# A change to a kernel

A Trainium2 kernel in raw Bass. Each change is traced through the code before it is run; then its result is given, and at the end why.

## The inputs

From the reference program:

~~~python
kernel_name = 'mk_conv_seq_d1_conv_nchw256_r4_8aa79f'
~~~

The reference program's inputs, by name, type and shape:

~~~text
x: float32 [16, 64, 16, 16]
L0_conv_norm1_g: float32 [64]
L0_conv_norm1_b: float32 [64]
L0_conv_in_w: float32 [192, 64]
L0_conv_in_b: float32 [192]
L0_conv_out_w: float32 [64, 64]
L0_conv_out_b: float32 [64]
L0_conv_proj_w: float32 [64, 64]
L0_conv_proj_b: float32 [64]
L0_conv_norm2_g: float32 [64]
L0_conv_norm2_b: float32 [64]
L0_conv_fc1_w: float32 [256, 64]
L0_conv_fc1_b: float32 [256]
L0_conv_fc2_w: float32 [64, 256]
L0_conv_fc2_b: float32 [64]
~~~

## The kernel

This version passes the check below. Parts that the changes do not touch are left out, as marked.

~~~python
from contextlib import ExitStack
import numpy as np
import concourse.bass as bass
from concourse import mybir
F32 = mybir.dt.float32
F32R = mybir.dt.float32r
ALU = mybir.AluOpType
ACT = mybir.ActivationFunctionType
AX = mybir.AxisListType
B, C, HH, WW = 16, 64, 16, 16
WIN, SHIFT = 8, 4
HEADS = 8
D = C // HEADS
HIDDEN = 4 * C
EPS = 1e-6
P = 128
TOK = HH * WW
TILES = B // 2
L = WIN * WIN
BLK = TOK // P
GRP = BLK * 2
SLOTS = 4
RG = SLOTS * D
M2 = HIDDEN // P
STEP = 2 * TOK
STEPS = TILES // 2
ALL = TILES * TOK
QB = 3
VB = 4
NV = 10
B1, BQK, QS, BV, OUTB, PROJB, B2, FC2B, FC1B = 0, 1, 2, 3, 4, 5, 6, 7, 8
E_VEC = P
E_SEL = E_VEC + NV
E_SPREAD = E_SEL + 8
E_ONES = E_SPREAD + 16
E_ROW = E_ONES + 2
E_G1 = E_ROW + 2
E_IN = E_G1 + 2
EARLY = E_IN + 3 * C
LATE = HIDDEN + M2 * C + 2 * P + C
def swin_block_kernel(nc, x_tok_d, x_ch_d, early_d, late_d, out_d):
    ctx = ExitStack()
    with ctx:
        def sb(name, shape, dtype=F32):
            return ctx.enter_context(nc.sbuf_tensor(name, shape, dtype))
        def bank(name, n=1):
            return ctx.enter_context(nc.psum_tensor(name, [P, n, 512], F32))
        def sem(name):
            return ctx.enter_context(nc.semaphore(name))
        x_tok = sb("x_tok", [P, ALL])
        x_ch = sb("x_ch", [P, ALL])
        early = sb("early", [P, EARLY])
        late = sb("late", [P, LATE])
        ident = early[:, 0:P]
        vec = early[:, E_VEC:E_VEC + NV]
        sel8 = early[:, E_SEL:E_SEL + 8]
        spread16 = early[:, E_SPREAD:E_SPREAD + 16]
        ones2 = early[:, E_ONES:E_ONES + 2]
        row_mask = early[:, E_ROW:E_ROW + 2]
        g1 = early[:, E_G1:E_G1 + 1]
        g2 = early[:, E_G1 + 1:E_G1 + 2]
        w_in_t = early[:, E_IN:EARLY]
# ... lines 63 to 77 left out
        minus_sel = sb("minus_sel", [P, 4, 2, L], F32R)
        zeros = sb("zeros", [P, P])
# ... lines 80 to 86 left out
        qk = sb("qk", [P, QB, 2, TOK])
        masked = sb("masked", [P, QB, SLOTS, 2, TOK])
# ... lines 89 to 96 left out
        attn = sb("attn", [P, TOK])
        y_all = sb("y_all", [P, ALL])
        y_sq = sb("y_sq", [P, TOK])
        y_mean = sb("y_mean", [P, BLK, 2])
        y_msq = sb("y_msq", [P, BLK, 2])
        y_var = sb("y_var", [P, BLK, 2])
        rstd2 = sb("rstd2", [P, BLK, 2])
        z_all = sb("z_all", [P, ALL])
# ... lines 105 to 108 left out
        ps_m = bank("ps_m", 2)
        ps_u = bank("ps_u")
        ps_o = bank("ps_o")
        ps_h = [ps_s, ps_m]
        early_loaded = sem("early_loaded")
# ... lines 114 to 118 left out
        masked_zeroed = [sem(f"masked_zeroed{i}") for i in range(QB)]
# ... lines 120 to 126 left out
        minus_sel_made = sem("minus_sel_made")
# ... lines 128 to 139 left out
        qkv_projected = sem("qkv_projected")
        qk_copied = sem("qk_copied")
        v_copied = sem("v_copied")
        k_masked = [sem(f"k_masked{i}") for i in range(QB)]
        q_masked = [sem(f"q_masked{i}") for i in range(QB)]
        scores_done = sem("scores_done")
        max_found = sem("max_found")
# ... lines 147 to 151 left out
        sums_transposed = sem("sums_transposed")
# ... lines 153 to 156 left out
        y_done = sem("y_done")
        y_squared = sem("y_squared")
        y_summed = sem("y_summed")
        y_mean_done = sem("y_mean_done")
        y_msq_done = sem("y_msq_done")
        y_var_done = sem("y_var_done")
        y_rstd_done = sem("y_rstd_done")
        y_rstd_spread = sem("y_rstd_spread")
        z_done = sem("z_done")
        fc1_done = sem("fc1_done")
# ... lines 167 to 171 left out
        XTOK = [(0, 1), (1, 2), (2, 4), (4, 8)]
        def xtok_load(k):
            return next(i for i, (a, b) in enumerate(XTOK) if a <= k < b)
        def tile_ok(k):
            return 0 <= k < TILES
        def tokens(k):
            return slice(k * TOK, (k + 1) * TOK)
        block = ctx.enter_context(nc.Block())
        @block.sync
        def _(sp):
            def mask_heads(k):
                b = k % QB
                sp.wait_ge(qk_copied, k + 1)
                if k < QB:
                    sp.wait_ge(masked_zeroed[k], 1)
                else:
                    sp.wait_ge(scores_shifted, 2 * (k - QB) + 2)
                for dst, src, done in ((0, C, k_masked[b]), (C, 0, q_masked[b])):
                    for g in range(2):
                        for h in range(SLOTS):
                            r = RG * g + D * h
                            sp.dma_start(masked[dst + r:dst + r + D, b, h],
                                         qk[src + r:src + r + D, b]).then_inc(done, 16)
            for i, (a, b) in enumerate(XTOK[:2]):
                sp.dma_start(x_tok[:, a * TOK:b * TOK], x_tok_d[:, a * TOK:b * TOK]).then_inc(xtok_loaded[i], 16)
            for k in range(TILES):
                mask_heads(k)
            for s in range(STEPS):
                sp.wait_ge(result_done, s + 1)
                sp.dma_start(out_d[:, s * STEP:(s + 1) * STEP], result[:, s % 2]).then_inc(stored[s], 16)
            for s in range(STEPS):
                sp.wait_ge(stored[s], 16)
        @block.tensor
        def _(pe):
            def warm_up(products):
                for _ in range(products):
                    nc.tensor.matmul(ps_t[:, 0, 0:P], zeros[:], zeros[:], start=True, stop=True)
            def x_transpose(k):
                pe.wait_ge(x_scaled, k + 1)
                if k >= 1:
                    pe.wait_ge(v_copied, 2 * k)
                for n in range(BLK):
                    ins = nc.tensor.transpose(ps_m[:, 0, n * P:(n + 1) * P],
                                              xhat[:, k % 2, n * P:(n + 1) * P], ident)
                ins.then_inc(x_transposed, 1)
            def project_qkv(k):
                pe.wait_ge(xn_copied, k + 1)
                for w in range(2):
                    r = slice(C * w, C * w + C)
                    for s in range(2):
                        nc.tensor.matmul(ps_m[C * s:C * s + C, w, 0:TOK], w_qkv[r, C * s:C * s + C], xn[r, k % 2, :],
                                         start=True, stop=True, tile_position=(C * w, C * s))
                for n in range(BLK):
                    for w in range(2):
                        r = slice(C * w, C * w + C)
                        for u in range(2):
                            t = slice((2 * n + u) * L, (2 * n + u + 1) * L)
                            ins = nc.tensor.matmul(ps_m[C * u:C * u + C, w, TOK + n * C:TOK + (n + 1) * C],
                                                   xn[r, k % 2, t], w_qkv[r, 2 * C:3 * C],
                                                   start=True, stop=True, tile_position=(C * w, C * u))
                ins.then_inc(qkv_projected, 1)
            def score_unit(ps, base, stationary, k, w, n, g, u):
                b = k % QB
# ... lines 235 to 237 left out
                                        masked[r:r + RG, b, :, w, t], start=(n == 0), stop=True,
                                        skip_group_check=True, tile_position=(r, L * u))
            def scores_ready(k, w):
                if w == 0:
                    pe.wait_ge(k_masked[k % QB], 128 * (k // QB) + 128)
                if k + w >= 1:
                    pe.wait_ge(max_found, 2 * k + w)
            def scores_t_ready(k, w):
                if w == 0:
                    pe.wait_ge(q_masked[k % QB], 128 * (k // QB) + 128)
                if k + w >= 1:
                    pe.wait_ge(probs_done, 2 * k + w)
            def scores(k, w):
                scores_ready(k, w)
                for n in range(BLK):
                    for g in range(2):
                        for u in range(2):
                            ins = score_unit(ps_s, 0, qk, k, w, n, g, u)
                ins.then_inc(scores_done, 1)
            def scores_both(k, w, j):
                scores_ready(k, w)
# ... lines 259 to 283 left out
            def weigh_values(k, w):
                pe.wait_ge(probs_done, 2 * k + w + 1)
                if w == 0:
                    pe.wait_ge(v_copied, 2 * k + 2)
                    if k >= 1:
                        pe.wait_ge(sums_transposed, k)
                    if k == 0:
                        pe.wait_ge(vz_set, 2)
                u5 = ps_u[:].rearrange("q o (w n e g i) -> q (o w) n e g i", w=2, n=BLK, e=2, g=2)
                for g in range(2):
                    for n in range(BLK):
                        for h in range(SLOTS):
                            c = ((g * BLK + n) * SLOTS + h) * L
                            ins = nc.tensor.matmul(u5[32 * h:32 * h + 32, w, n, :, g, :],
                                                   vz[:, k % VB, w, n, SLOTS * g + h, :], probs[:, w, c:c + L],
                                                   start=True, stop=True, tile_position=(0, 32 * h))
                ins.then_inc(values_weighed, 1)
            def project_out(k):
                pe.wait_ge(attn_done, k + 1)
                if k == 0:
                    pe.wait_ge(late_weights_made, 6)
                if k >= 1:
                    pe.wait_ge(z_done, k)
                o4 = ps_o[:, 0, 0:TOK].rearrange("q (n u i) -> q n u i", n=BLK, u=2)
                for u in range(2):
                    for w in range(2):
                        ins = nc.tensor.matmul(o4[C * w:C * w + C, :, u, :], w_out[:, u, :], attn[:, w * P:(w + 1) * P],
                                               start=True, stop=True, tile_position=(0, C * w))
                ins.then_inc(out_projected, 1)
            def y_sum(k):
                pe.wait_ge(y_done, k + 1)
                pe.wait_ge(y_squared, k + 1)
                for n in range(BLK):
                    c = k * TOK + n * P
                    nc.tensor.matmul(ps_o[:, 0, 4 * n:4 * n + 2], y_all[:, c:c + P], ones2, start=True, stop=True)
                    ins = nc.tensor.matmul(ps_o[:, 0, 4 * n + 2:4 * n + 4], y_sq[:, n * P:(n + 1) * P], ones2,
                                           start=True, stop=True)
                ins.then_inc(y_summed, 1)
            def y_spread(k):
                pe.wait_ge(y_rstd_done, k + 1)
                for n in range(BLK):
                    for w in range(2):
                        ins = nc.tensor.matmul(ps_o[C * w:C * w + C, 0, n * P:(n + 1) * P],
                                               rstd2[:, n, w:w + 1].to_broadcast([P, C]), ident,
                                               start=True, stop=True, tile_position=(0, C * w))
                ins.then_inc(y_rstd_spread, 1)
            def fc1(s, m):
                pe.wait_ge(z_done, 2 * s + 2)
                if s == 0:
                    pe.wait_ge(w_fc1_made, 1)
                if s >= 1:
                    pe.wait_ge(gelu_done, 2 * (s - 1) + m + 1)
                for w in range(2):
                    r = slice(C * w, C * w + C)
                    ins = nc.tensor.matmul(ps_h[m][:, w, :], w_fc1[r, m * P:(m + 1) * P],
                                           z_all[r, s * STEP:(s + 1) * STEP],
                                           start=True, stop=True, tile_position=(C * w, 0))
                ins.then_inc(fc1_done, 1)
            def fc2(s):
                pe.wait_ge(gelu_done, 2 * s + 2)
                if s >= 2:
                    pe.wait_ge(result_done, s - 1)
                for m in range(M2):
                    for w in range(2):
                        ins = nc.tensor.matmul(ps_t[C * w:C * w + C, s % 2, :], w_fc2_t[:, m * C:(m + 1) * C],
                                               hidden[:, s % 2, m, w, :], start=(m == 0), stop=(m == M2 - 1),
                                               tile_position=(0, C * w))
                ins.then_inc(fc2_done, 1)
# ... lines 352 to 362 left out
            def fc1_mean():
                pe.wait_ge(w_fc1_scaled, 1)
                nc.tensor.matmul(ps_o[:, 0, TOK:2 * TOK], mean_w[:], w_fc1_s[0:C, :],
                                 start=True, stop=True).then_inc(w_fc1_mean_done, 1)
            def bias_of_v():
                pe.wait_ge(late_weights_made, 5)
                for w in range(2):
                    ins = nc.tensor.matmul(ps_o[C * w:C * w + C, 0, C + 4:C + 5], w_out[:, 0, :], b_v[:],
                                           start=True, stop=True)
                ins.then_inc(late_products_done, 1)
            def slot(t):
                more = tile_ok(t + 1)
                if more:
                    scores_both(t + 1, 0, t)
                else:
                    scores_t(t, 0)
                shift_scores(t, 0)
                if tile_ok(t - 2):
                    y_sum(t - 2)
                if tile_ok(t + 2):
                    project_qkv(t + 2)
                if tile_ok(t - 1):
                    weigh_values(t - 1, 1)
                if more:
                    scores_both(t + 1, 1, t)
                else:
                    scores_t(t, 1)
                shift_scores(t, 1)
                if t == 0:
                    fc1_mean()
                    bias_of_v()
                if tile_ok(t + 3):
                    x_transpose(t + 3)
                if tile_ok(t - 2):
                    y_spread(t - 2)
                weigh_values(t, 0)
                if tile_ok(t - 1):
                    project_out(t - 1)
            pe.wait_ge(zeros_set, 1)
            warm_up(6)
            pe.wait_ge(early_loaded, 16)
            nc.tensor.matmul(ps_o[:, 0, 0:1], w_in_t[0:C, 0:2 * C], vec[0:C, B1:B1 + 1],
                             start=True, stop=True).then_inc(bias_product_done, 1)
            pe.wait_ge(mean_w_set, 1)
            pe.wait_ge(w_in_scaled, 1)
            nc.tensor.matmul(ps_u[:, 0, 0:3 * C], mean_w[:], w_scaled[0:C, :],
                             start=True, stop=True).then_inc(w_in_mean_done, 1)
            warm_up(4)
            x_transpose(0)
            warm_up(2)
            pe.wait_ge(w_qkv_made, 1)
            project_qkv(0)
            x_transpose(1)
            project_qkv(1)
            pe.wait_ge(b_qk_made, 1)
            late_products()
            warm_up(4)
            scores(0, 0)
            x_transpose(2)
            scores(0, 1)
            for t in range(TILES):
                slot(t)
            weigh_values(TILES - 1, 1)
            y_sum(TILES - 2)
            fc1(0, 0)
            fc1(0, 1)
            y_spread(TILES - 2)
            project_out(TILES - 1)
            fc1(1, 0)
            y_sum(TILES - 1)
            fc1(1, 1)
            fc2(0)
            y_spread(TILES - 1)
            fc1(2, 0)
            fc1(2, 1)
            fc2(1)
            fc1(3, 0)
            fc1(3, 1)
            fc2(2)
            fc2(3)
        @block.vector
        def _(dve):
            def groups(ap):
                return ap.rearrange("q (n c) -> q n c", n=GRP)
            def ln1_stats(k):
                b = k % 2
                dve.wait_ge(xtok_loaded[xtok_load(k)], 16)
                if k >= 2:
                    dve.wait_ge(x_var_done, k - 1)
                for n in range(GRP):
                    c = k * TOK + n * C
                    nc.vector.bn_stats(stats1[:, b, n, :], x_tok[:, c:c + C]).then_inc(x_stats_done, 1)
                dve.wait_ge(x_stats_done, GRP * k + GRP)
                for n in range(GRP):
                    ins = nc.vector.bn_aggr(mv1[:, b, n, :], stats1[:, b, n, :])
                ins.then_inc(x_moments_done, 1)
            def find_max(k, w):
                dve.wait_ge(scores_done, 2 * k + w + 1)
                if k >= 1:
                    dve.wait_ge(max_transposed, k)
                nc.vector.tensor_reduce(row_max[:, 16 * w:16 * w + 16],
                                        ps_s[:].rearrange("q g (h j) -> q (g h) j", j=L),
                                        axis=AX.X, op=ALU.max).then_inc(max_found, 1)
            def transpose_max(k):
                dve.wait_ge(max_found, 2 * k + 2)
                if k >= 1:
                    dve.wait_ge(max_spread, k)
                nc.vector.transpose(max_t[:], row_max[:]).then_inc(max_transposed, 1)
            def normalise(k):
                dve.wait_ge(values_weighed, 2 * k + 2)
                if k >= 1:
                    dve.wait_ge(attn_scaled, k)
                nc.vector.transpose(sums[:].rearrange("q n r -> q (n r)"), ps_u[:, 0, :]).then_inc(sums_transposed, 1)
                dve.wait_ge(sums_transposed, k + 1)
                nc.vector.reciprocal(recip[:], sums[:, :, 2 * D:2 * D + 2]).then_inc(recip_done, 1)
                dve.wait_ge(recip_done, k + 1)
                if k >= 1:
                    dve.wait_ge(attn_done, k)
                nc.vector.tensor_tensor(attn_tok[:].rearrange("q n (u d) -> q n u d", u=2),
                                        sums[:, :, 0:2 * D].rearrange("q n (u d) -> q n u d", u=2),
                                        recip[:].unsqueeze(3).to_broadcast([P, 16, 2, D]),
                                        op=ALU.mult).then_inc(attn_scaled, 1)
                dve.wait_ge(attn_scaled, k + 1)
                if k >= 1:
                    dve.wait_ge(out_projected, k)
                nc.vector.transpose(attn[:], attn_tok[:].rearrange("q n e -> q (n e)")).then_inc(attn_done, 1)
            def residual(k):
                dve.wait_ge(out_projected, k + 1)
                if k == 0:
                    dve.wait_ge(xch_loaded, 16)
                    dve.wait_ge(late_weights_made, 6)
                nc.vector.scalar_tensor_tensor(y_all[:, tokens(k)], ps_o[:, 0, 0:TOK], b_out[:, 0:1], x_ch[:, tokens(k)],
                                               op0=ALU.add, op1=ALU.add).then_inc(y_done, 1)
            def ln2_var(k):
                dve.wait_ge(y_summed, k + 1)
                if k >= 1:
                    dve.wait_ge(y_var_done, k)
                o = ps_o[:, 0, 0:8].rearrange("q (n s w) -> q n s w", n=BLK, s=2)
                nc.vector.tensor_copy(y_mean[:], o[:, :, 0, :]).then_inc(y_mean_done, 1)
                dve.wait_ge(y_mean_done, k + 1)
                nc.vector.tensor_tensor(y_msq[:], y_mean[:], o[:, :, 0, :], op=ALU.mult).then_inc(y_msq_done, 1)
                dve.wait_ge(y_msq_done, k + 1)
                if k >= 1:
                    dve.wait_ge(y_rstd_done, k)
                nc.vector.scalar_tensor_tensor(y_var[:], o[:, :, 1, :], EPS, y_msq[:],
                                               op0=ALU.add, op1=ALU.subtract).then_inc(y_var_done, 1)
            def ln2_scale(k):
                dve.wait_ge(y_rstd_spread, k + 1)
                nc.vector.tensor_tensor(z_all[:, tokens(k)], y_all[:, tokens(k)], ps_o[:, 0, 0:TOK],
                                        op=ALU.mult).then_inc(z_done, 1)
            def late_weights():
                dve.wait_ge(late_products_done, 1)
                for u in range(2):
                    nc.vector.tensor_scalar(w_out[:, u, :], ps_o[:, 0, 0:C], row_mask[:, u:u + 1], None,
                                            op0=ALU.mult).then_inc(late_weights_made, 1)
                nc.vector.tensor_tensor(b_fc1[:], ps_o[:, 0, C + 1:C + 1 + M2], vec[:, FC1B:FC1B + M2],
                                        op=ALU.add).then_inc(late_weights_made, 1)
                nc.vector.tensor_tensor(b_out[:], ps_o[:, 0, C:C + 1], vec[:, PROJB:PROJB + 1],
                                        op=ALU.add).then_inc(late_weights_made, 1)
                nc.vector.tensor_tensor(b_v[:], ps_o[:, 0, C + 3:C + 4], vec[:, BV:BV + 1],
                                        op=ALU.add).then_inc(late_weights_made, 1)
                nc.vector.tensor_scalar(w_fc1_s[:], w_fc1_t, g2, None, op0=ALU.mult).then_inc(w_fc1_scaled, 1)
            def late_bias():
                dve.wait_ge(late_weights_made, 5)
# ... lines 527 to 545 left out
            def slot(t):
                if tile_ok(t + 1):
                    find_max(t + 1, 0)
                if tile_ok(t - 2):
                    ln2_var(t - 2)
                if tile_ok(t - 1):
                    normalise(t - 1)
                if tile_ok(t + 1):
                    find_max(t + 1, 1)
                    transpose_max(t + 1)
                if t == 0:
                    late_bias()
                if tile_ok(t - 2):
                    ln2_scale(t - 2)
                if tile_ok(t + 4):
                    ln1_stats(t + 4)
                if tile_ok(t - 1):
                    residual(t - 1)
            nc.vector.memset(zeros[:], 0.0).then_inc(zeros_set, 1)
            nc.vector.memset(mean_w[:], 1.0 / C).then_inc(mean_w_set, 1)
            nc.vector.memset(masked[:, 0].rearrange("q h w t -> q (h w t)"), 0.0).then_inc(masked_zeroed[0], 1)
            ln1_stats(0)
            dve.wait_ge(early_loaded, 16)
            nc.vector.tensor_scalar(w_scaled[:, 0:C], w_in_t[:, 0:C], g1, float(D) ** -0.5,
                                    op0=ALU.mult, op1=ALU.mult)
            nc.vector.tensor_scalar(w_scaled[:, C:3 * C], w_in_t[:, C:3 * C], g1, None,
                                    op0=ALU.mult).then_inc(w_in_scaled, 1)
            dve.wait_ge(bias_product_done, 1)
            nc.vector.tensor_scalar(b_qk[:], ps_o[:, 0, 0:1], vec[:, BQK:BQK + 1], vec[:, QS:QS + 1],
                                    op0=ALU.add, op1=ALU.mult).then_inc(b_qk_made, 1)
            dve.wait_ge(w_in_mean_done, 1)
            dve.wait_ge(w_in_scaled, 1)
            nc.vector.tensor_tensor(w_qkv[:], w_scaled[:], ps_u[:, 0, 0:3 * C], op=ALU.subtract).then_inc(w_qkv_made, 1)
            ln1_stats(1)
            nc.vector.tensor_copy(minus_sel[:].rearrange("q a u j -> q (a u) j"),
                                  sel8.unsqueeze(2).to_broadcast([P, 8, L])).then_inc(minus_sel_made, 1)
            ln1_stats(2)
            nc.vector.memset(masked[:, 2].rearrange("q h w t -> q (h w t)"), 0.0).then_inc(masked_zeroed[2], 1)
            ln1_stats(3)
            late_weights()
            find_max(0, 0)
            find_max(0, 1)
            transpose_max(0)
            set_ones()
            for t in range(TILES):
                slot(t)
            ln2_var(TILES - 2)
            normalise(TILES - 1)
# ... lines 594 to 602 left out
        def _(act):
            def copy_xn(k):
                act.wait_ge(x_transposed, k + 1)
                if k >= 2:
                    act.wait_ge(qkv_projected, k - 1)
                nc.scalar.activation(xn[:, k % 2, :], ps_m[:, 0, 0:TOK], ACT.Copy).then_inc(xn_copied, 1)
            def copy_qk(k):
                act.wait_ge(qkv_projected, k + 1)
                if k == 0:
                    act.wait_ge(b_qk_made, 1)
                if k >= QB:
                    act.wait_ge(scores_shifted, 2 * (k - QB) + 2)
                nc.scalar.activation(qk[:, k % QB], ps_m[:, :, 0:TOK], ACT.Identity,
                                     bias=b_qk[:, 0:1]).then_inc(qk_copied, 1)
            def copy_v(k):
                if k < VB:
                    act.wait_ge(vz_zeroed, k + 1)
                if k >= VB:
                    act.wait_ge(values_weighed, 2 * (k - VB) + 2)
                for u in range(2):
                    r = slice(L * u, L * u + L)
                    nc.scalar.activation(
                        vz[r, k % VB, :, :, :, D * u:D * u + D].rearrange("q w n h d -> q w (n h) d"),
                        ps_m[r, :, TOK:TOK + P].rearrange("q w (m d) -> q w m d", d=D),
                        ACT.Copy).then_inc(v_copied, 1)
            def exponentiate(k, w):
                act.wait_ge(scores_shifted, 2 * k + w + 1)
                if k >= 1:
                    act.wait_ge(values_weighed, 2 * (k - 1) + w + 1)
                nc.scalar.activation(probs[:, w, :], ps_t[:].rearrange("q g c -> q (g c)"), ACT.Exp).then_inc(probs_done, 1)
            def square_y(k):
                act.wait_ge(y_done, k + 1)
                if k >= 1:
                    act.wait_ge(y_summed, k)
                nc.scalar.activation(y_sq[:], y_all[:, tokens(k)], ACT.Square).then_inc(y_squared, 1)
            def gelu(s, m):
                act.wait_ge(fc1_done, 2 * s + m + 1)
                if s == 0 and m == 0:
                    act.wait_ge(late_weights_made, 3)
                if s >= 2:
                    act.wait_ge(fc2_done, s - 1)
                nc.scalar.activation(hidden[:, s % 2, m], ps_h[m][:], ACT.Gelu,
                                     bias=b_fc1[:, m:m + 1]).then_inc(gelu_done, 1)
            def slot(t):
                exponentiate(t, 0)
                if tile_ok(t + 2):
                    copy_qk(t + 2)
                    copy_v(t + 2)
                exponentiate(t, 1)
                if tile_ok(t + 3):
                    copy_xn(t + 3)
                if tile_ok(t - 1):
                    square_y(t - 1)
            act.dma_start(early[:], early_d).then_inc(early_loaded, 16)
            for i, (a, b) in enumerate(XTOK[2:], 2):
                act.dma_start(x_tok[:, a * TOK:b * TOK], x_tok_d[:, a * TOK:b * TOK]).then_inc(xtok_loaded[i], 16)
                if i == 2:
                    act.dma_start(late[:], late_d).then_inc(late_loaded, 16)
            act.dma_start(x_ch[:], x_ch_d).then_inc(xch_loaded, 16)
            copy_xn(0)
            copy_qk(0)
            copy_v(0)
            copy_xn(1)
            copy_qk(1)
            copy_v(1)
            copy_xn(2)
            for t in range(TILES):
                slot(t)
            gelu(0, 0)
            gelu(0, 1)
            square_y(TILES - 1)
            gelu(1, 0)
            gelu(1, 1)
            for s in range(2, STEPS):
                for m in range(M2):
                    gelu(s, m)
        @block.gpsimd
        def _(pool):
            def groups(ap):
                return ap.rearrange("q (n c) -> q n c", n=GRP)
            def ln1_rstd(k):
                b = k % 2
                pool.wait_ge(x_moments_done, k + 1)
                nc.gpsimd.tensor_scalar(var1[:, b, :], mv1[:, b, :, 1], 1.0, EPS,
                                        op0=ALU.mult, op1=ALU.add).then_inc(x_var_done, 1)
                pool.wait_ge(x_var_done, k + 1)
                nc.gpsimd.tensor_tensor(rstd1[:, b, :], var1[:, b, :], minus_half[:], op=ALU.pow).then_inc(x_rstd_done, 1)
            def ln1_scale(k):
                b = k % 2
                pool.wait_ge(x_rstd_done, k + 1)
                if k >= 2:
                    pool.wait_ge(x_transposed, k - 1)
                nc.gpsimd.tensor_tensor(groups(xhat[:, b, :]), groups(x_tok[:, tokens(k)]),
                                        rstd1[:, b, :].unsqueeze(2).to_broadcast([P, GRP, C]),
                                        op=ALU.mult).then_inc(x_scaled, 1)
            def spread_max(k):
                pool.wait_ge(max_transposed, k + 1)
                if k >= 2:
                    pool.wait_ge(scores_shifted, 2 * (k - 2) + 2)
                nc.gpsimd.tensor_tensor(max_x[:, k % 2, :].rearrange("q (n i) -> q n i", n=16),
                                        max_t[:].unsqueeze(1).to_broadcast([P, 16, 32]),
                                        spread16.unsqueeze(2).to_broadcast([P, 16, 32]),
                                        op=ALU.mult).then_inc(max_spread, 1)
            def ln2_rstd(k):
                pool.wait_ge(y_var_done, k + 1)
                if k >= 1:
                    pool.wait_ge(y_rstd_spread, k)
                nc.gpsimd.tensor_tensor(rstd2[:].rearrange("q n w -> q (n w)"), y_var[:].rearrange("q n w -> q (n w)"),
                                        minus_half[:], op=ALU.pow).then_inc(y_rstd_done, 1)
            def zero_values(b):
                nc.gpsimd.memset(vz[:, b].rearrange("q w n h e -> q (w n h e)"), 0.0).then_inc(vz_zeroed, 1)
            def slot(t):
                if tile_ok(t - 2):
                    ln2_rstd(t - 2)
                if tile_ok(t + 1):
                    spread_max(t + 1)
                if tile_ok(t + 4):
                    ln1_rstd(t + 4)
                    ln1_scale(t + 4)
            nc.gpsimd.memset(minus_half[:], -0.5).then_inc(half_set, 1)
            zero_values(0)
            pool.wait_ge(half_set, 1)
            ln1_rstd(0)
            ln1_scale(0)
            nc.gpsimd.memset(masked[:, 1].rearrange("q h w t -> q (h w t)"), 0.0).then_inc(masked_zeroed[1], 1)
            ln1_rstd(1)
            ln1_scale(1)
            zero_values(1)
            ln1_rstd(2)
            ln1_scale(2)
            zero_values(2)
            pool.wait_ge(early_loaded, 16)
            zero_values(3)
            spread_max(0)
            ln1_rstd(3)
            ln1_scale(3)
            for t in range(TILES):
                slot(t)
            ln2_rstd(TILES - 2)
            ln2_rstd(TILES - 1)
def kernel(**inputs):
# ... lines 744 to 750 left out
    q = np.arange(P)
    ident = np.eye(P, dtype=f)
    row_ch = (q // D // 2 % 2 * SLOTS + q // 32) * D + q % D
    sel8 = np.zeros((P, 4, 2), f)
    sel8[q, q % 32 // 8, q // L] = -1
    spread16 = np.zeros((P, 8, 2), f)
    spread16[q, q % 8, q // 32 % 2] = 1
    ones2 = np.zeros((P, 2), f)
    ones2[q, q // C] = 1.0 / C
    row_mask = np.zeros((P, 2), f)
    row_mask[q, q // D % 2] = 1
    def twice(v):
        return np.concatenate([v, v], 0)
    in_b = a["in_b"]
    q_scale = np.where(q < C, float(D) ** -0.5, 1.0).astype(f)
    vecs = np.stack([twice(a["norm1_b"]), in_b[:2 * C], q_scale, in_b[2 * C:][row_ch],
                     twice(a["out_b"]), twice(a["proj_b"]), twice(a["norm2_b"]),
                     twice(a["fc2_b"]), a["fc1_b"][:P], a["fc1_b"][P:]], 1)
    early = np.concatenate([ident, vecs, sel8.reshape(P, 8), spread16.reshape(P, 16), ones2, row_mask,
                            twice(a["norm1_g"])[:, None], twice(a["norm2_g"])[:, None], twice(a["in_w"].T)], 1)
    late = np.concatenate([twice(a["fc1_w"].T),
                           a["fc2_w"].T.reshape(M2, P, C).transpose(1, 0, 2).reshape(P, M2 * C),
                           twice(a["in_w"][2 * C:].T[:, row_ch]), twice(a["out_w"][:, row_ch]),
# ... lines 774 to 776 left out
    for name, v in (("x_tok_d", x_tok), ("x_ch_d", x_ch), ("early_d", early), ("late_d", late)):
        arrays[name] = np.ascontiguousarray(v)
        args.append(nc.dram_tensor(name, v.shape, mybir.dt.from_np(v.dtype), kind="ExternalInput").ap())
    args.append(nc.dram_tensor("out_d", (P, ALL), F32, kind="ExternalOutput").ap())
# ... lines 781 to 786 left out
~~~

## The check

Each version is built for the chip and then run in the instruction-level simulator with its race detector on. The run must end, and the outputs must be finite and agree with the reference within bounds. A version can fail by a data race, a semaphore race, a deadlock, NaN or inf, wrong values, a read of memory that it has not written, or a refusal by the build. The simulator fills memory that was never written with NaN and refuses most reads of bytes that still belong to an earlier tile. The race detector takes semaphore waits and drains, with what follows from them, as order. Queue order serves between TensorE's matmuls and transposes, except in the row-tile case below; on another engine it does not order a compute instruction's write after an earlier compute instruction's read, whatever the distance. It also counts as data races, when nothing orders them, two engines on one PSUM bank and 32-partition quadrant, reads included; two matmuls from different row tiles of one tiling mode into one bank and quadrant; and two Pool instructions in which different Q7 cores both read or both write the same 16 partitions, the cores being counted from each operand's start partition. A wait on an engine's compute instruction covers its earlier compute instructions. Most reads of SBUF or PSUM bytes last written under another tensor's name are refused, padding included.

## Change 1, to the kernel above

~~~diff
--- before.py
+++ after.py
@@ -25,15 +25,17 @@
 STEP = 2 * TOK
 STEPS = TILES // 2
 ALL = TILES * TOK
-QB = 3
-VB = 4
+QB = 4
+VB = 5
+AHEAD = 3
 NV = 10
 B1, BQK, QS, BV, OUTB, PROJB, B2, FC2B, FC1B = 0, 1, 2, 3, 4, 5, 6, 7, 8
 E_VEC = P
 E_SEL = E_VEC + NV
 E_SPREAD = E_SEL + 8
 E_ONES = E_SPREAD + 16
-E_ROW = E_ONES + 2
+E_SLOT = E_ONES + 2
+E_ROW = E_SLOT + SLOTS
 E_G1 = E_ROW + 2
 E_IN = E_G1 + 2
 EARLY = E_IN + 3 * C
@@ -56,6 +58,7 @@
         sel8 = early[:, E_SEL:E_SEL + 8]
         spread16 = early[:, E_SPREAD:E_SPREAD + 16]
         ones2 = early[:, E_ONES:E_ONES + 2]
+        slot_mask = early[:, E_SLOT:E_SLOT + SLOTS]
         row_mask = early[:, E_ROW:E_ROW + 2]
         g1 = early[:, E_G1:E_G1 + 1]
         g2 = early[:, E_G1 + 1:E_G1 + 2]
@@ -97,7 +100,6 @@
         attn = sb("attn", [P, TOK])
         y_all = sb("y_all", [P, ALL])
         y_sq = sb("y_sq", [P, TOK])
-        y_mean = sb("y_mean", [P, BLK, 2])
         y_msq = sb("y_msq", [P, BLK, 2])
         y_var = sb("y_var", [P, BLK, 2])
         rstd2 = sb("rstd2", [P, BLK, 2])
@@ -140,6 +142,7 @@
         qkv_projected = sem("qkv_projected")
         qk_copied = sem("qk_copied")
         v_copied = sem("v_copied")
+        k_masked_first = sem("k_masked_first")
         k_masked = [sem(f"k_masked{i}") for i in range(QB)]
         q_masked = [sem(f"q_masked{i}") for i in range(QB)]
         scores_done = sem("scores_done")
@@ -157,7 +160,6 @@
         y_done = sem("y_done")
         y_squared = sem("y_squared")
         y_summed = sem("y_summed")
-        y_mean_done = sem("y_mean_done")
         y_msq_done = sem("y_msq_done")
         y_var_done = sem("y_var_done")
         y_rstd_done = sem("y_rstd_done")
@@ -176,26 +178,26 @@
             return 0 <= k < TILES
         def tokens(k):
             return slice(k * TOK, (k + 1) * TOK)
+        def spread_bank(k):
+            return ps_m[:, 1, :] if k < TILES - 2 else ps_u[:, 0, :]
         block = ctx.enter_context(nc.Block())
         @block.sync
         def _(sp):
-            def mask_heads(k):
+            def mask_heads(k, dst, src, done):
                 b = k % QB
                 sp.wait_ge(qk_copied, k + 1)
                 if k < QB:
                     sp.wait_ge(masked_zeroed[k], 1)
                 else:
                     sp.wait_ge(scores_shifted, 2 * (k - QB) + 2)
-                for dst, src, done in ((0, C, k_masked[b]), (C, 0, q_masked[b])):
-                    for g in range(2):
-                        for h in range(SLOTS):
-                            r = RG * g + D * h
-                            sp.dma_start(masked[dst + r:dst + r + D, b, h],
-                                         qk[src + r:src + r + D, b]).then_inc(done, 16)
+                for h in range(SLOTS):
+                    sp.dma_start(masked[dst + h:dst + C:SLOTS, b, h], qk[src + h:src + C:SLOTS, b]).then_inc(done, 16)
             for i, (a, b) in enumerate(XTOK[:2]):
                 sp.dma_start(x_tok[:, a * TOK:b * TOK], x_tok_d[:, a * TOK:b * TOK]).then_inc(xtok_loaded[i], 16)
-            for k in range(TILES):
-                mask_heads(k)
+            mask_heads(0, C, 0, q_masked[0])
+            for k in range(1, TILES):
+                mask_heads(k, 0, C, k_masked[k % QB])
+                mask_heads(k, C, 0, q_masked[k % QB])
             for s in range(STEPS):
                 sp.wait_ge(result_done, s + 1)
                 sp.dma_start(out_d[:, s * STEP:(s + 1) * STEP], result[:, s % 2]).then_inc(stored[s], 16)
@@ -216,6 +218,8 @@
                 ins.then_inc(x_transposed, 1)
             def project_qkv(k):
                 pe.wait_ge(xn_copied, k + 1)
+                if k >= AHEAD + 3:
+                    pe.wait_ge(z_done, k - AHEAD - 2)
                 for w in range(2):
                     r = slice(C * w, C * w + C)
                     for s in range(2):
@@ -238,13 +242,15 @@
                                         masked[r:r + RG, b, :, w, t], start=(n == 0), stop=True,
                                         skip_group_check=True, tile_position=(r, L * u))
             def scores_ready(k, w):
-                if w == 0:
-                    pe.wait_ge(k_masked[k % QB], 128 * (k // QB) + 128)
+                if w == 0 and k == 0:
+                    pe.wait_ge(k_masked_first, 2)
+                elif w == 0:
+                    pe.wait_ge(k_masked[k % QB], 64 * (k // QB) + (64 if k % QB else 0))
                 if k + w >= 1:
                     pe.wait_ge(max_found, 2 * k + w)
             def scores_t_ready(k, w):
                 if w == 0:
-                    pe.wait_ge(q_masked[k % QB], 128 * (k // QB) + 128)
+                    pe.wait_ge(q_masked[k % QB], 64 * (k // QB) + 64)
                 if k + w >= 1:
                     pe.wait_ge(probs_done, 2 * k + w)
             def scores(k, w):
@@ -303,7 +309,7 @@
                 if k == 0:
                     pe.wait_ge(late_weights_made, 6)
                 if k >= 1:
-                    pe.wait_ge(z_done, k)
+                    pe.wait_ge(y_var_done, k)
                 o4 = ps_o[:, 0, 0:TOK].rearrange("q (n u i) -> q n u i", n=BLK, u=2)
                 for u in range(2):
                     for w in range(2):
@@ -314,16 +320,24 @@
                 pe.wait_ge(y_done, k + 1)
                 pe.wait_ge(y_squared, k + 1)
                 for n in range(BLK):
-                    c = k * TOK + n * P
-                    nc.tensor.matmul(ps_o[:, 0, 4 * n:4 * n + 2], y_all[:, c:c + P], ones2, start=True, stop=True)
-                    ins = nc.tensor.matmul(ps_o[:, 0, 4 * n + 2:4 * n + 4], y_sq[:, n * P:(n + 1) * P], ones2,
-                                           start=True, stop=True)
+                    for s in range(2):
+                        for j in range(4):
+                            c = n * P + 32 * j
+                            src = y_sq[:, c:c + 32] if s else y_all[:, k * TOK + c:k * TOK + c + 32]
+                            ins = nc.tensor.matmul(ps_o[32 * j:32 * j + 32, 0, 4 * n + 2 * s:4 * n + 2 * s + 2], src, ones2,
+                                                   start=True, stop=True, tile_position=(0, 32 * j))
                 ins.then_inc(y_summed, 1)
             def y_spread(k):
                 pe.wait_ge(y_rstd_done, k + 1)
+                if k < TILES - 2:
+                    pe.wait_ge(v_copied, 2 * min(k + AHEAD + 3, TILES))
+                elif k == TILES - 2:
+                    pe.wait_ge(sums_transposed, TILES)
+                else:
+                    pe.wait_ge(z_done, k)
                 for n in range(BLK):
                     for w in range(2):
-                        ins = nc.tensor.matmul(ps_o[C * w:C * w + C, 0, n * P:(n + 1) * P],
+                        ins = nc.tensor.matmul(spread_bank(k)[C * w:C * w + C, n * P:(n + 1) * P],
                                                rstd2[:, n, w:w + 1].to_broadcast([P, C]), ident,
                                                start=True, stop=True, tile_position=(0, C * w))
                 ins.then_inc(y_rstd_spread, 1)
@@ -377,12 +391,12 @@
                 else:
                     scores_t(t, 0)
                 shift_scores(t, 0)
+                if tile_ok(t + AHEAD):
+                    project_qkv(t + AHEAD)
+                if tile_ok(t - 1):
+                    weigh_values(t - 1, 1)
                 if tile_ok(t - 2):
                     y_sum(t - 2)
-                if tile_ok(t + 2):
-                    project_qkv(t + 2)
-                if tile_ok(t - 1):
-                    weigh_values(t - 1, 1)
                 if more:
                     scores_both(t + 1, 1, t)
                 else:
@@ -391,54 +405,58 @@
                 if t == 0:
                     fc1_mean()
                     bias_of_v()
-                if tile_ok(t + 3):
-                    x_transpose(t + 3)
-                if tile_ok(t - 2):
-                    y_spread(t - 2)
+                if tile_ok(t + AHEAD + 1):
+                    x_transpose(t + AHEAD + 1)
                 weigh_values(t, 0)
                 if tile_ok(t - 1):
                     project_out(t - 1)
+                if tile_ok(t - 2):
+                    y_spread(t - 2)
             pe.wait_ge(zeros_set, 1)
-            warm_up(6)
+            warm_up(8)
             pe.wait_ge(early_loaded, 16)
             nc.tensor.matmul(ps_o[:, 0, 0:1], w_in_t[0:C, 0:2 * C], vec[0:C, B1:B1 + 1],
                              start=True, stop=True).then_inc(bias_product_done, 1)
+            warm_up(4)
             pe.wait_ge(mean_w_set, 1)
             pe.wait_ge(w_in_scaled, 1)
             nc.tensor.matmul(ps_u[:, 0, 0:3 * C], mean_w[:], w_scaled[0:C, :],
                              start=True, stop=True).then_inc(w_in_mean_done, 1)
-            warm_up(4)
+            warm_up(6)
             x_transpose(0)
             warm_up(2)
             pe.wait_ge(w_qkv_made, 1)
             project_qkv(0)
-            x_transpose(1)
-            project_qkv(1)
             pe.wait_ge(b_qk_made, 1)
             late_products()
             warm_up(4)
+            x_transpose(1)
+            warm_up(2)
+            project_qkv(1)
             scores(0, 0)
             x_transpose(2)
             scores(0, 1)
+            project_qkv(2)
+            x_transpose(3)
             for t in range(TILES):
                 slot(t)
             weigh_values(TILES - 1, 1)
             y_sum(TILES - 2)
             fc1(0, 0)
-            fc1(0, 1)
             y_spread(TILES - 2)
             project_out(TILES - 1)
+            fc1(0, 1)
             fc1(1, 0)
             y_sum(TILES - 1)
+            fc2(0)
             fc1(1, 1)
-            fc2(0)
+            fc1(2, 0)
             y_spread(TILES - 1)
-            fc1(2, 0)
+            fc2(1)
             fc1(2, 1)
-            fc2(1)
             fc1(3, 0)
+            fc2(2)
             fc1(3, 1)
-            fc2(2)
             fc2(3)
         @block.vector
         def _(dve):
@@ -495,21 +513,21 @@
                                                op0=ALU.add, op1=ALU.add).then_inc(y_done, 1)
             def ln2_var(k):
                 dve.wait_ge(y_summed, k + 1)
-                if k >= 1:
-                    dve.wait_ge(y_var_done, k)
+                dve.wait_ge(y_msq_done, k + 1)
+                if k >= 1:
+                    dve.wait_ge(y_rstd_done, k)
                 o = ps_o[:, 0, 0:8].rearrange("q (n s w) -> q n s w", n=BLK, s=2)
-                nc.vector.tensor_copy(y_mean[:], o[:, :, 0, :]).then_inc(y_mean_done, 1)
-                dve.wait_ge(y_mean_done, k + 1)
-                nc.vector.tensor_tensor(y_msq[:], y_mean[:], o[:, :, 0, :], op=ALU.mult).then_inc(y_msq_done, 1)
-                dve.wait_ge(y_msq_done, k + 1)
-                if k >= 1:
-                    dve.wait_ge(y_rstd_done, k)
                 nc.vector.scalar_tensor_tensor(y_var[:], o[:, :, 1, :], EPS, y_msq[:],
                                                op0=ALU.add, op1=ALU.subtract).then_inc(y_var_done, 1)
             def ln2_scale(k):
                 dve.wait_ge(y_rstd_spread, k + 1)
-                nc.vector.tensor_tensor(z_all[:, tokens(k)], y_all[:, tokens(k)], ps_o[:, 0, 0:TOK],
+                nc.vector.tensor_tensor(z_all[:, tokens(k)], y_all[:, tokens(k)], spread_bank(k)[:, 0:TOK],
                                         op=ALU.mult).then_inc(z_done, 1)
+            def mask_k_first():
+                dve.wait_ge(qk_copied, 1)
+                for h in range(2):
+                    ins = nc.vector.tensor_scalar(masked[0:C, 0, h], qk[C:P, 0], slot_mask[C:P, h:h + 1], None, op0=ALU.mult)
+                ins.then_inc(k_masked_first, 1)
             def late_weights():
                 dve.wait_ge(late_products_done, 1)
                 for u in range(2):
@@ -546,21 +564,21 @@
             def slot(t):
                 if tile_ok(t + 1):
                     find_max(t + 1, 0)
+                if tile_ok(t + AHEAD + 2):
+                    ln1_stats(t + AHEAD + 2)
+                if tile_ok(t - 1):
+                    normalise(t - 1)
                 if tile_ok(t - 2):
                     ln2_var(t - 2)
-                if tile_ok(t - 1):
-                    normalise(t - 1)
                 if tile_ok(t + 1):
                     find_max(t + 1, 1)
                     transpose_max(t + 1)
                 if t == 0:
                     late_bias()
+                if tile_ok(t - 1):
+                    residual(t - 1)
                 if tile_ok(t - 2):
                     ln2_scale(t - 2)
-                if tile_ok(t + 4):
-                    ln1_stats(t + 4)
-                if tile_ok(t - 1):
-                    residual(t - 1)
             nc.vector.memset(zeros[:], 0.0).then_inc(zeros_set, 1)
             nc.vector.memset(mean_w[:], 1.0 / C).then_inc(mean_w_set, 1)
             nc.vector.memset(masked[:, 0].rearrange("q h w t -> q (h w t)"), 0.0).then_inc(masked_zeroed[0], 1)
@@ -577,16 +595,16 @@
             dve.wait_ge(w_in_scaled, 1)
             nc.vector.tensor_tensor(w_qkv[:], w_scaled[:], ps_u[:, 0, 0:3 * C], op=ALU.subtract).then_inc(w_qkv_made, 1)
             ln1_stats(1)
-            nc.vector.tensor_copy(minus_sel[:].rearrange("q a u j -> q (a u) j"),
-                                  sel8.unsqueeze(2).to_broadcast([P, 8, L])).then_inc(minus_sel_made, 1)
             ln1_stats(2)
-            nc.vector.memset(masked[:, 2].rearrange("q h w t -> q (h w t)"), 0.0).then_inc(masked_zeroed[2], 1)
-            ln1_stats(3)
+            mask_k_first()
             late_weights()
             find_max(0, 0)
+            ln1_stats(3)
             find_max(0, 1)
             transpose_max(0)
+            nc.vector.memset(masked[:, 3].rearrange("q h w t -> q (h w t)"), 0.0).then_inc(masked_zeroed[3], 1)
             set_ones()
+            ln1_stats(4)
             for t in range(TILES):
                 slot(t)
             ln2_var(TILES - 2)
@@ -635,6 +653,18 @@
                 if k >= 1:
                     act.wait_ge(y_summed, k)
                 nc.scalar.activation(y_sq[:], y_all[:, tokens(k)], ACT.Square).then_inc(y_squared, 1)
+            def mask_k_first():
+                act.wait_ge(qk_copied, 1)
+                act.wait_ge(masked_zeroed[0], 1)
+                for h in range(2, SLOTS):
+                    ins = nc.scalar.activation(masked[0:C, 0, h], qk[C:P, 0], ACT.Copy, scale=slot_mask[C:P, h:h + 1])
+                ins.then_inc(k_masked_first, 1)
+            def square_mean(k):
+                act.wait_ge(y_summed, k + 1)
+                if k >= 1:
+                    act.wait_ge(y_var_done, k)
+                nc.scalar.activation(y_msq[:], ps_o[:, 0, 0:8].rearrange("q (n s w) -> q n s w", n=BLK, s=2)[:, :, 0, :],
+                                     ACT.Square).then_inc(y_msq_done, 1)
             def gelu(s, m):
                 act.wait_ge(fc1_done, 2 * s + m + 1)
                 if s == 0 and m == 0:
@@ -645,12 +675,14 @@
                                      bias=b_fc1[:, m:m + 1]).then_inc(gelu_done, 1)
             def slot(t):
                 exponentiate(t, 0)
-                if tile_ok(t + 2):
-                    copy_qk(t + 2)
-                    copy_v(t + 2)
+                if tile_ok(t + AHEAD):
+                    copy_qk(t + AHEAD)
+                    copy_v(t + AHEAD)
+                if tile_ok(t - 2):
+                    square_mean(t - 2)
                 exponentiate(t, 1)
-                if tile_ok(t + 3):
-                    copy_xn(t + 3)
+                if tile_ok(t + AHEAD + 1):
+                    copy_xn(t + AHEAD + 1)
                 if tile_ok(t - 1):
                     square_y(t - 1)
             act.dma_start(early[:], early_d).then_inc(early_loaded, 16)
@@ -659,21 +691,28 @@
                 if i == 2:
                     act.dma_start(late[:], late_d).then_inc(late_loaded, 16)
             act.dma_start(x_ch[:], x_ch_d).then_inc(xch_loaded, 16)
+            act.wait_ge(early_loaded, 16)
+            nc.scalar.activation(minus_sel[:].rearrange("q a u j -> q (a u) j"), sel8.unsqueeze(2).to_broadcast([P, 8, L]),
+                                 ACT.Copy).then_inc(minus_sel_made, 1)
             copy_xn(0)
             copy_qk(0)
+            mask_k_first()
             copy_v(0)
             copy_xn(1)
             copy_qk(1)
             copy_v(1)
             copy_xn(2)
+            copy_qk(2)
+            copy_v(2)
+            copy_xn(3)
             for t in range(TILES):
                 slot(t)
+            square_mean(TILES - 2)
             gelu(0, 0)
+            square_y(TILES - 1)
             gelu(0, 1)
-            square_y(TILES - 1)
-            gelu(1, 0)
-            gelu(1, 1)
-            for s in range(2, STEPS):
+            square_mean(TILES - 1)
+            for s in range(1, STEPS):
                 for m in range(M2):
                     gelu(s, m)
         @block.gpsimd
@@ -712,30 +751,35 @@
             def zero_values(b):
                 nc.gpsimd.memset(vz[:, b].rearrange("q w n h e -> q (w n h e)"), 0.0).then_inc(vz_zeroed, 1)
             def slot(t):
+                if tile_ok(t + AHEAD + 2):
+                    ln1_rstd(t + AHEAD + 2)
+                    ln1_scale(t + AHEAD + 2)
                 if tile_ok(t - 2):
                     ln2_rstd(t - 2)
                 if tile_ok(t + 1):
                     spread_max(t + 1)
-                if tile_ok(t + 4):
-                    ln1_rstd(t + 4)
-                    ln1_scale(t + 4)
+            def zero_masked(b):
+                nc.gpsimd.memset(masked[:, b].rearrange("q h w t -> q (h w t)"), 0.0).then_inc(masked_zeroed[b], 1)
             nc.gpsimd.memset(minus_half[:], -0.5).then_inc(half_set, 1)
-            zero_values(0)
+            zero_masked(1)
             pool.wait_ge(half_set, 1)
             ln1_rstd(0)
             ln1_scale(0)
-            nc.gpsimd.memset(masked[:, 1].rearrange("q h w t -> q (h w t)"), 0.0).then_inc(masked_zeroed[1], 1)
+            zero_values(0)
             ln1_rstd(1)
             ln1_scale(1)
-            zero_values(1)
             ln1_rstd(2)
             ln1_scale(2)
-            zero_values(2)
-            pool.wait_ge(early_loaded, 16)
-            zero_values(3)
-            spread_max(0)
+            zero_values(1)
+            zero_masked(2)
             ln1_rstd(3)
             ln1_scale(3)
+            pool.wait_ge(early_loaded, 16)
+            for b in range(2, VB):
+                zero_values(b)
+            spread_max(0)
+            ln1_rstd(4)
+            ln1_scale(4)
             for t in range(TILES):
                 slot(t)
             ln2_rstd(TILES - 2)
@@ -751,6 +795,10 @@
     q = np.arange(P)
     ident = np.eye(P, dtype=f)
     row_ch = (q // D // 2 % 2 * SLOTS + q // 32) * D + q % D
+    qk_ch = (q % C // 32 * SLOTS + q % SLOTS) * D + q % 32 // SLOTS
+    slot_mask = np.zeros((P, SLOTS), f)
+    slot_mask[q, q % SLOTS] = 1
+    in_w = np.concatenate([a["in_w"][qk_ch[:C]], a["in_w"][C + qk_ch[:C]], a["in_w"][2 * C:]], 0)
     sel8 = np.zeros((P, 4, 2), f)
     sel8[q, q % 32 // 8, q // L] = -1
     spread16 = np.zeros((P, 8, 2), f)
@@ -763,11 +811,11 @@
         return np.concatenate([v, v], 0)
     in_b = a["in_b"]
     q_scale = np.where(q < C, float(D) ** -0.5, 1.0).astype(f)
-    vecs = np.stack([twice(a["norm1_b"]), in_b[:2 * C], q_scale, in_b[2 * C:][row_ch],
+    vecs = np.stack([twice(a["norm1_b"]), np.concatenate([in_b[:C][qk_ch[:C]], in_b[C:2 * C][qk_ch[:C]]]), q_scale, in_b[2 * C:][row_ch],
                      twice(a["out_b"]), twice(a["proj_b"]), twice(a["norm2_b"]),
                      twice(a["fc2_b"]), a["fc1_b"][:P], a["fc1_b"][P:]], 1)
-    early = np.concatenate([ident, vecs, sel8.reshape(P, 8), spread16.reshape(P, 16), ones2, row_mask,
-                            twice(a["norm1_g"])[:, None], twice(a["norm2_g"])[:, None], twice(a["in_w"].T)], 1)
+    early = np.concatenate([ident, vecs, sel8.reshape(P, 8), spread16.reshape(P, 16), ones2, slot_mask, row_mask,
+                            twice(a["norm1_g"])[:, None], twice(a["norm2_g"])[:, None], twice(in_w.T)], 1)
     late = np.concatenate([twice(a["fc1_w"].T),
                            a["fc2_w"].T.reshape(M2, P, C).transpose(1, 0, 2).reshape(P, M2 * C),
                            twice(a["in_w"][2 * C:].T[:, row_ch]), twice(a["out_w"][:, row_ch]),
~~~

### Trace

1. Hunks in order.
 - QB is 4, VB is 5 and AHEAD is 3; `E_SLOT` adds four columns to `early`.
 - `y_mean` and its semaphore go; `k_masked_first` comes.
 - `spread_bank` puts the rstd spread in ps_m bank 1 for k < 6 and in ps_u for 6 and 7.
 - `mask_heads` becomes four DMAs per half with partition step 4; tile 0's K half goes to DVE and ACT.
 - `project_qkv` waits on z_done; the score waits use 64s; `project_out` waits on y_var_done; `y_sum` uses four column tiles; `y_spread` gets bank waits.
 - The PE, DVE, ACT and Pool slots and prologues and the PE and ACT tails are changed or reordered; ACT's `square_mean` writes `y_msq`; ACT makes `minus_sel`.
 - On the host, Q and K channels are permuted by `qk_ch`.

2. Layout of `early`. The host order is ones2, slot_mask, row_mask, which matches E_ONES+2, E_SLOT+4. Width is 128+10+8+16+2+4+2+2+192 = 364, on both sides. Growth elsewhere is about 8 KiB (masked), 2 KiB (qk) and one vz slot, modest against large headroom.

3. Does the permutation match the mask? Row p holds group p//32, slot p%4, depth p%32//4, channel (4g+h)*8+d. `masked[dst + h:dst + C:SLOTS, b, h]` copies rows with p%4 = h, 16 rows of [2,256]. `score_unit` takes 32 rows from r, one group. The bias uses the same `qk_ch`, Q and K share it, and V rows stay natural. The dot products are unchanged.

4. Tile 0's K half. DVE writes h = 0,1 and ACT h = 2,3 into `masked[0:C, 0, h]` from `qk[C:P, 0]`. Inputs and scalar start at partition 64 together, so DVE's two SBUF inputs share a quadrant. Is the write after DVE's own memset ordered? DVE waits qk_copied 1; ACT's copy_qk(0) waited b_qk_made, a DVE instruction later than the memset. ACT also waits masked_zeroed[0]. PE waits `k_masked_first` 2, which needs both increments. All four h slices are full writes, with zeros where the mask is 0, so tile 4's stepped DMA finds zeros in the other rows.

5. Mask counts. Tile 0: q_masked[0] = 64. Tile 4: k_masked[0] wait is 64*1+0 = 64, the first increments of that semaphore; q_masked[0] wait 128. Tile 5: 128 for both. Each is the complete total, and tile k is issued only after scores_shifted 2(k-4)+2. masked_zeroed[1] and [2] come from Pool, [0] and [3] from DVE.

6. ps_m bank 1, shared by projection and spread. Slot t issues project_qkv(t+3), then y_spread(t-2). The spread waits v_copied 2*min(t+4, 8), so copy_qk and copy_v of tile t+3 have read. At t=2 that is 12; at t=5 it is 16. The next project_qkv(k) waits z_done k-5: k=6 in slot 3 waits 1, after y_spread(0) in slot 2; k=7 waits 2. Exact.
 In slots 5 to 7 no projection intervenes: what keeps y_spread(4) off ln2_scale(3)'s read? It waits y_rstd_done 5, from Pool after y_var_done 5, and DVE's ln2_var(4) in slot 6 follows ln2_scale(3) in slot 5. A wait covers earlier DVE work. x_transpose touches bank 0 only.

7. fc1(0,1) writes both ps_m banks but waits z_done 2 only. Does ln2_scale(5) race it? PE issued y_spread(6) earlier and waited y_rstd_done 7; ln2_var(6) follows DVE slot 7, which contains ln2_scale(5). That closes it. fc1(0,0) uses ps_s, last read by find_max(7,1) in slot 6; sums_transposed 7 was waited in weigh_values(7,0).

8. ps_u. y_spread(6) waits sums_transposed 8, so normalise(7) has read. y_spread(7) waits z_done 7, after ln2_scale(6).

9. ps_o. Chain for tile k: project_out, residual, y_sum (y_done k+1), square_mean (y_summed), ln2_var (y_msq_done), project_out(k+1) (y_var_done k+1). ACT and DVE reads of the bank are serial. y_msq is rewritten after y_var_done k; y_var after y_rstd_done k. The old y_mean waits went with their buffer. Four column tiles write disjoint quadrants with all 128 rows, and nothing accumulates; the start flags only clear bits.

10. Prologue cycle? DVE's ln1_stats(3) follows find_max(0,0), which needs scores(0,0), then proj(1), x_transpose(1), v_copied 2, vz_zeroed 1: Pool gives that after tile 0. x_transpose(2) needs x_scaled 3 and v_copied 4, hence vz_zeroed 2, given before Pool waits for moments of tile 3. x_transpose(3) needs vz_zeroed 3; Pool first runs ln1_scale(3), needing x_transposed 2, already met. spread_max(0) needs transpose_max(0), and scores(0,1) precede proj(2). Then ln1_stats(4) needs x_var_done 3. No cycle.

11. Middle slot t=3. PE: proj(6), weigh(2,1), y_sum(1). ACT: copy_v(6) waits values_weighed 4, met in slot 2; square_mean(1) waits y_sum(1), which needs nothing later from ACT. DVE: ln1_stats(8) is absent, normalise(2), ln2_var(1). Pool's ln2_rstd(1) then spread_max(4). project_out(2) waits y_var_done 2, and y_spread(1) comes after it, as residual(2) comes before ln2_scale(1). Every wait points backwards.

12. Pool rewrites rstd1[b] two tiles on. Before that write it waits x_var_done k+1 on its own later instruction, which covers ln1_scale(k-2).

13. Tail. ACT: square_mean(6), gelu(0,0), square_y(7), gelu(0,1), square_mean(7). PE: y_sum(7) waits y_squared 8, before which ACT needs y_sum(6), fc1(0,0) and project_out(7). fc2(0) needs gelu_done 2. fc1(1,1) needs 2, fc1(2,0) needs 3, fc2(1) needs 4, fc2(2) needs 6 with fc1(2,1) issued. gelu(3,0) needs fc2_done 2. DVE's remaining order is left out (`finish`, partly); the old PE order also had fc2(0) before and fc2(1) after y_spread(7).

14. `minus_sel` on ACT waits early_loaded 16, writes F32R by a Copy, one increment as before; its reader `shift_scores` is left out. `set_ones` is left out, so its coverage of five vz slots is not visible. vz slot reuse: copy_v(5) waits values_weighed 2, correct for VB = 5.

15. Weighing: no printed line gives a fault. The riskiest new access is the spread into ps_m bank 1, closed by `pe.wait_ge(v_copied, 2 * min(k + AHEAD + 3, TILES))` on one side and `pe.wait_ge(z_done, k - AHEAD - 2)` on the other. The residual risk is in the hidden helpers. The forecast is a pass.

Verdict before the run: it passes the check (chance of passing: 80 in 100).

### Result

The version passed the check. It also gave the right result on a Trainium2 chip.

## Why change 1 passed

A near version failed with a data race:

~~~text
PsumBankConflict: PSUM bank conflict (core 0): PE WRITE(ps_m) and the earlier DVE READ(ps_m) both use PSUM bank 5, partitions 0-31, and nothing orders them: the earlier instruction is DVE instruction #161 and engine PE is only synchronized with DVE instructions through #160.
Prior Instruction I-1595 : DVE TensorTensor wait:S[y_rstd_spread]>=7 out=[dt.float32@z_all_set+1536:[[2048, 128], [1, 256]]] in=[dt.float32@y_all_set+1536:[[2048, 128], [1, 256]], dt.float32@ps_m_set+512:[[1024, 128], [1, 256]]] op=AluOpType.mult  update:S[z_done]++1
[cut]
~~~

From that version to this one:

~~~diff
--- before.py
+++ after.py
@@ -179,4 +179,6 @@
         def tokens(k):
             return slice(k * TOK, (k + 1) * TOK)
+        def spread_bank(k):
+            return ps_m[:, 1, :] if k < TILES - 2 else ps_u[:, 0, :]
         block = ctx.enter_context(nc.Block())
         @block.sync
@@ -328,8 +330,13 @@
             def y_spread(k):
                 pe.wait_ge(y_rstd_done, k + 1)
-                pe.wait_ge(v_copied, 2 * min(k + AHEAD + 3, TILES))
+                if k < TILES - 2:
+                    pe.wait_ge(v_copied, 2 * min(k + AHEAD + 3, TILES))
+                elif k == TILES - 2:
+                    pe.wait_ge(sums_transposed, TILES)
+                else:
+                    pe.wait_ge(z_done, k)
                 for n in range(BLK):
                     for w in range(2):
-                        ins = nc.tensor.matmul(ps_m[C * w:C * w + C, 1, n * P:(n + 1) * P],
+                        ins = nc.tensor.matmul(spread_bank(k)[C * w:C * w + C, n * P:(n + 1) * P],
                                                rstd2[:, n, w:w + 1].to_broadcast([P, C]), ident,
                                                start=True, stop=True, tile_position=(0, C * w))
@@ -515,5 +522,5 @@
             def ln2_scale(k):
                 dve.wait_ge(y_rstd_spread, k + 1)
-                nc.vector.tensor_tensor(z_all[:, tokens(k)], y_all[:, tokens(k)], ps_m[:, 1, 0:TOK],
+                nc.vector.tensor_tensor(z_all[:, tokens(k)], y_all[:, tokens(k)], spread_bank(k)[:, 0:TOK],
                                         op=ALU.mult).then_inc(z_done, 1)
             def mask_k_first():
~~~

The easiest place to break was the bank that takes the rstd spread. `ps_h = [ps_s, ps_m]`, so `fc1(0, 1)` writes both banks of ps_m. Its wait on z_done asks for only 2, and its other wait, `pe.wait_ge(w_fc1_made, 1)`, is on a semaphore whose setter is not printed.

The near version spread every tile into ps_m bank 1. Its reader in the message is `ln2_scale(6)`: `S[y_rstd_spread]>=7`, reading `ps_m_set+512` and writing `z_all_set+1536`. PE was synchronized with DVE only through #160, and the read is #161. The PE writer is not named. It is likely `fc1(0, 1)`, the first printed PE write to ps_m after `y_spread(TILES - 2)`.

Here `spread_bank` sends tiles 6 and 7 to ps_u, so ps_m's last DVE reader is `ln2_scale(5)` in slot 7. `y_spread(6)` waits y_rstd_done 7, which follows `ln2_var(6)`, a later DVE instruction. `project_out(7)` also waits attn_done 8. `fc1(0, 1)` comes after both.

In ps_u, `pe.wait_ge(sums_transposed, TILES)` orders the first spread after the transpose in `normalise(7)`, which reads ps_u. `pe.wait_ge(z_done, k)` with k = 7 orders the second after `ln2_scale(6)`.

The deciding rule is the checker's, from the message and the check's statement: PE and DVE on one PSUM bank and quadrant need an order, reads included. The Trainium skill's PSUM page calls the same overlap a hardware error.

The trace in hindsight. The forecast was right. Step 7 decided it: it asked whether `fc1(0, 1)` races the spread's reader in ps_m and closed it through y_rstd_done 7 and `ln2_var(6)`. Step 8 closed the move to ps_u. Step 15 ranked the ps_m spread riskiest but named the waits that guard it against the projection, not the tail writer which the near version's message points to.

No step's conclusion is false here, but step 7's "waits z_done 2 only" leaves out `pe.wait_ge(w_fc1_made, 1)`, which `fc1` also makes for s = 0.

Step 10 passes over `late_products`, step 13 rests partly on the left-out DVE tail (the name `finish` is in no printed line), and step 14 leaves `shift_scores` and `set_ones` open. The result settles those doubts for the check: no deadlock in the tail, and no fault from `minus_sel` on ACT or from five vz slots.

To carry over. When a product moves to another PSUM bank, list every later writer of that bank, aliases such as `ps_h` and the reordered tail included. For each one, find the wait that covers the bank's last reader on the other engine.
